# A change to a kernel

A Trainium2 kernel in raw Bass. Each change is traced through the code before it is run; then its result is given, and at the end why.

## The inputs

From the reference program:

~~~python
kernel_name = 'mk_adj_preln_d2_adj_512_702b9b'
_drawn_inputs = setup_inputs
def setup_inputs(seed: int = 0):
    np.random.seed(seed)
    _w = jnp.asarray
    def _rec_inputs():
        import jax
        import jax.numpy as jnp
        _gk = jax.random.key(seed)
        x = -0.0002928 + 1 * jax.random.normal(jax.random.fold_in(_gk, 1), (4096, 512), jnp.float32)
        _w = (1.0 + jnp.arange(4096, dtype=jnp.float32)) ** -0.5
        _w = _w / _w.mean()
        _pij = jnp.clip(0.00195312 * _w[:, None] * _w[None, :], 0.0, 1.0)
        _a = jax.random.uniform(jax.random.fold_in(_gk, 2), (4096, 4096)) < _pij
        _af = _a.astype(jnp.float32)
        adj = _af
        return x, adj
    x, adj = _rec_inputs()
    def _L0_gnn_setup():
        import jax, jax.numpy as jnp
        import numpy as np
        N = 8192
        D_IN = 512
        D_OUT = 512
        NEG_BIG = -9000000000000000.0
        key = jax.random.key(seed)
        kx, ka, kw, kb, kn, ke = jax.random.split(key, 6)
        x = jax.random.normal(kx, (N, D_IN), dtype=jnp.float32)
        adj = (jax.random.uniform(ka, (N, N)) > 0.9).astype(jnp.float32)
        stdv = 1.0 / np.sqrt(D_OUT)
        weight = jax.random.uniform(kw, (D_IN, D_OUT), minval=-stdv, maxval=stdv, dtype=jnp.float32)
        bias = jax.random.uniform(kb, (D_OUT,), minval=-stdv, maxval=stdv, dtype=jnp.float32)
        node_w = jax.random.uniform(kn, (D_IN, 1), minval=-1.0, maxval=1.0, dtype=jnp.float32)
        stdv_e = 1.0 / np.sqrt(D_IN)
        edge_w = jax.random.uniform(ke, (D_IN, D_IN), minval=-stdv_e, maxval=stdv_e, dtype=jnp.float32)
        return {'x': x, 'adj': adj, 'weight': weight, 'bias': bias, 'node_w': node_w, 'edge_w': edge_w}
    _L0_gnn_all = _L0_gnn_setup()
    _L0_gnn_in = {k: v for k, v in _L0_gnn_all.items() if k in ('weight', 'bias', 'node_w', 'edge_w', )}
    del _L0_gnn_all
    def _L1_gnn_setup():
        import jax, jax.numpy as jnp
        import numpy as np
        key = jax.random.key(seed)
        k1, k2, k3 = jax.random.split(key, 3)
        N, D_in, D_out = (8192, 512, 512)
        features = jax.random.normal(k1, (N, D_in), dtype=jnp.float32)
        adj = jax.random.uniform(k2, (N, N), dtype=jnp.float32)
        limit = float(np.sqrt(6.0 / (D_in + D_out)))
        weight = jax.random.uniform(k3, (D_in, D_out), dtype=jnp.float32, minval=-limit, maxval=limit)
        return {'features': features, 'adj': adj, 'weight': weight}
    _L1_gnn_all = _L1_gnn_setup()
    _L1_gnn_in = {k: v for k, v in _L1_gnn_all.items() if k in ('weight', )}
    del _L1_gnn_all
    return {
        "x": x,
        "adj": adj,
        "L0_gnn_weight": _L0_gnn_in["weight"],
        "L0_gnn_bias": _L0_gnn_in["bias"],
        "L0_gnn_node_w": _L0_gnn_in["node_w"],
        "L0_gnn_edge_w": _L0_gnn_in["edge_w"],
        "L1_gnn_weight": _L1_gnn_in["weight"],
    }
def setup_inputs(seed=0):
    import zlib
    import numpy as np
    out = dict(_drawn_inputs(seed))
    spreads = {}
    factors = {'L0_gnn_weight': 29.767, 'L0_gnn_node_w': 28.863, 'L0_gnn_edge_w': 35.327}
    for name, (base, spread) in spreads.items():
        noise = np.random.default_rng([zlib.crc32(name.encode()), seed]).standard_normal(out[name].shape)
        drawn = base * np.exp(spread * noise) if base else spread * noise
        out[name] = jnp.asarray(drawn.astype(out[name].dtype))
    for name, factor in factors.items():
        out[name] = (out[name] * factor).astype(out[name].dtype)
    return out
~~~

## The kernel

This version passes the check below. Parts that the changes do not touch are left out, as marked.

~~~python
from contextlib import ExitStack
import concourse.bass as bass
from concourse import mybir
import numpy as np
P = 128
N, D = 4096, 512
TILES = N // P
KD = D // P
CW = 512
CHUNKS = N // CW
BPC = CW // P
GT = 4
GROUPS = TILES // GT
EPS = 1e-5
NEG_BIG = -9000000000000000.0
H_SCALE = 64.0
W_SCALE = 64.0
G_SCALE = 8.0
S_SCALE = 16.0
P_SCALE = 256.0
Y_SCALE = 64.0
# ... lines 22 to 25 left out
class Row:
    def __init__(self, R, s, par):
        self.R, self.s, self.par = R, s, par
        self.tile = s * 2 + (SUPER * R + par)
        self.last = isinstance(s, int) and self.tile == TILES - 1
# ... lines 31 to 47 left out
def wait_from(engine, semaphore, value):
    if isinstance(value, int) and value <= 0:
        return
    engine.wait_ge(semaphore, value)
def build_program(nc, x, adj, weight, bias, node_w, edge_w, weight1, out):
    f32, f16 = mybir.dt.float32, mybir.dt.float16
    ALU, ACT, AX = mybir.AluOpType, mybir.ActivationFunctionType, mybir.AxisListType
    adj_16_dram = nc.dram_tensor("adj_16_scratch", (TILES, P, 2 * N), f16, kind="Internal").ap()[:, :, 0:N]
    y_dram = nc.dram_tensor("y_scratch", (TILES, P, 2, D), f16, kind="Internal").ap()
    scores_dram = nc.dram_tensor("scores_scratch", (TILES, P, N), f32, kind="Internal").ap()
    x1_dram = nc.dram_tensor("x1_scratch", (TILES, P, D), f32, kind="Internal").ap()
# ... lines 59 to 62 left out
    with ExitStack() as ctx:
        def sb(name, shape, dt):
            return ctx.enter_context(nc.sbuf_tensor(name, shape, dt))
        def sem(name):
            return ctx.enter_context(nc.semaphore(name))
        gT_hi = sb("gT_hi", [P, KD, N], f16)
        gT_lo = sb("gT_lo", [P, KD, N], f16)
        s_hi = sb("s_hi", [P, TILES, D], f16)
        s_lo = sb("s_lo", [P, TILES, D], f16)
        probs = sb("probs", [P, N], f32)
        adj_sb = sb("adj_sb", [P, 2, N], f32)
        w1_hl = sb("w1_hl", [P, 2, KD, D], f16)
        shared = sb("shared", [P, 8192], f16)
        g_cur = sb("g_cur", [P, 2, KD, P], f16)
        x_sb = sb("x_sb", [P, D], f32)
        scoresT_sb = sb("scoresT_sb", [P, 2, BPC, P], f32)
        loaded = sb("loaded", [P, 2, CW], f32)
        h1_sb = sb("h1_sb", [P, D], f32)
        h1T = sb("h1T", [P, 2, KD, P], f16)
# ... lines 82 to 92 stand in the diff
        node_neg = sb("node_neg", [P, 1], f32)
# ... lines 94 to 99 stand in the diff
        rough = sb("rough", [P, GT], f32)
        newton = sb("newton", [P, GT], f32)
        rstd = sb("rstd", [P, GT], f32)
        chunk_max = sb("chunk_max", [P, CHUNKS], f32)
        row_max = sb("row_max", [P, 1], f32)
        neg_max = sb("neg_max", [P, 1], f32)
        chunk_sum = sb("chunk_sum", [P, 2, CHUNKS], f32)
        row_sum = sb("row_sum", [P, 1], f32)
# ... lines 108 to 113 left out
        edge_hl = shared[:, 0:4096].rearrange("p (h k n) -> p h k n", h=2, k=KD)
        w_hl = shared[:, 4096:8192].rearrange("p (h k n) -> p h k n", h=2, k=KD)
        hT = probs[:, :].bitcast(f16).rearrange("p (s h k n) -> p s h k n", s=2, h=2, k=KD)
        xg = adj_sb[:, 0, :].rearrange("p (s t d) -> p s t d", s=2, t=GT)
        hg = adj_sb[:, 1, :].rearrange("p (s t d) -> p s t d", s=2, t=GT)
        stage_edge = s_lo[:, 24:32, :].rearrange("p a b -> p (a b)").bitcast(f32)
        stage_w = s_hi[:, 24:32, :].rearrange("p a b -> p (a b)").bitcast(f32)
# ... lines 121 to 126 left out
        y_hi = gT_hi[:, :, :].rearrange("p k n -> p (k n)").rearrange("p (j d) -> p j d", d=D)
        y_lo = gT_lo[:, :, :].rearrange("p k n -> p (k n)").rearrange("p (j d) -> p j d", d=D)
        adjT_grp = [adj_sb[:, :, :].rearrange("p s n -> p (s n)").bitcast(f16).rearrange("p (t n) -> p t n", t=GT),
                    s_hi[:, :, :].rearrange("p j d -> p (j d)").rearrange("p (t n) -> p t n", t=GT)]
        x1_grp = probs[:, :].rearrange("p (s t d) -> p s t d", s=2, t=GT)
        out_grp = s_lo[:, :, :].rearrange("p j d -> p (j d)").bitcast(f32).rearrange(
            "p (s t d) -> p s t d", s=4, t=GT)
        exact_adj = adj_sb[:, 0, :]
        exact_adjT = adj_sb[:, 1, :]
        exact_y = [s_hi[:, :, :].rearrange("p j d -> p (j d)").bitcast(f32).rearrange("p (j d) -> p j d", d=D),
                   s_lo[:, :, :].rearrange("p j d -> p (j d)").bitcast(f32).rearrange("p (j d) -> p j d", d=D)]
        exact_x1, exact_out = probs[:, 0:D], probs[:, D:2 * D]
        banks = ctx.enter_context(nc.psum_tensor("banks", [P, 8, 512], f32))
# ... lines 140 to 146 stand in the diff
        h1T_ps = y_ps = banks[:, 6, :]
        scoresT_ps = banks[:, 7, :]
        ident_made = sem("ident_made")
        ones_made = sem("ones_made")
        edge_in = sem("edge_in")
        weight_in = sem("weight_in")
        w1_in = sem("w1_in")
        node_in = sem("node_in")
        bias_in = sem("bias_in")
        w_hi_made = sem("w_hi_made")
        w_lo_made = sem("w_lo_made")
        xg_in = [sem("xg_in0"), sem("xg_in1")]
        stats_made = sem("stats_made")
        var_made = sem("var_made")
        rough_made = sem("rough_made")
        h_made = sem("h_made")
        hT_done = sem("hT_done")
        hT_hi_made = sem("hT_hi_made")
        hT_lo_made = sem("hT_lo_made")
        g_done = sem("g_done")
        g_hi_made = sem("g_hi_made")
        g_lo_made = sem("g_lo_made")
# ... lines 169 to 175 stand in the diff
        node_exp_made = sem("node_exp_made")
        node_total_done = sem("node_total_done")
        adj_in = [[sem("adj_in00"), sem("adj_in01")], [sem("adj_in10"), sem("adj_in11")]]
        x_in = sem("x_in")
        xb_made = sem("xb_made")
        g_cur_made = sem("g_cur_made")
        penalty_made = sem("penalty_made")
        score_done = sem("score_done")
# ... lines 184 to 233 left out
        def steps(engine, step, unroll_last=False, before=None):
# ... lines 235 to 251 left out
        def parts(i, row):
            if isinstance(i, int):
                return row is not None, 1 <= i <= TILES, i >= 2
            return True, True, True
        @block.sync
        def _(sp):
            sp.dma_start(xg[:, 0], x_groups[0]).then_inc(xg_in[0], 16)
            sp.dma_start(stage_edge.rearrange("p (k n) -> p k n", k=KD),
                         edge_w.rearrange("(k p) n -> p k n", p=P)).then_inc(edge_in, 16)
# ... lines 261 to 268 stand in the diff
            with sp.Fori(0, (GROUPS - 2) // 2) as s:
                for half_ in range(2):
                    g = s * 2 + half_
                    sp.wait_ge(h_made, g * GT + GT)
                    sp.dma_start(xg[:, half_], x_groups[bass.ds(g + 2, 1)].rearrange("o p t d -> (o p) t d")
                                 ).then_inc(xg_in[half_], 16)
            def load_adj(i, slot, hf):
                cols = slice(hf * N // 2, (hf + 1) * N // 2)
                sp.dma_start(adj_sb[:, slot, cols], adj_tiles[bass.ds(i, 1), :, cols].rearrange("o p n -> (o p) n")
                             ).then_inc(adj_in[slot][hf], 16)
            def load_x(i):
                sp.dma_start(x_sb[:, :], x_tiles[bass.ds(i, 1)].rearrange("o p d -> (o p) d")).then_inc(x_in, 16)
# ... lines 281 to 284 left out
            def load_scores(row, c):
                i = row.tile
                sp.wait_ge(masked, i * CHUNKS + (c - 1 if c >= 2 else 0))
                sp.dma_start(loaded[:, row.loaded_slot(c), :],
                             scores_dram[bass.ds(i, 1), :, c * CW:(c + 1) * CW].rearrange("o p n -> (o p) n")
                             ).then_inc(loaded_in[row.loaded_slot(c)], 16)
            def store_scoresT(row, c):
                slot = row.moved_slot(c)
                sp.wait_ge(scoresT_made, row.moved0 + c - row.R)
                sp.dma_start(scores_dram[c * BPC:(c + 1) * BPC, :, bass.ds(row.tile * P, P)].rearrange("b p n -> p b n"),
                             scoresT_sb[:, slot]).then_inc(scoresT_out[slot], 16)
            def store_y(y):
                sp.wait_ge(y_lo_made, y + 1)
                sp.dma_start(y_dram[bass.ds(y, 1)].rearrange("o p h d -> (o p) h d"), y_out[:, :, :]).then_inc(y_stored, 16)
            def store_adj_16(i, pair):
                sp.wait_ge(adj_16_made, i * CHUNKS + 2 * pair + 2)
                sp.dma_start(adj_16_dram[bass.ds(i, 1), :, pair * 2 * CW:(pair + 1) * 2 * CW].rearrange("o p n -> (o p) n"),
# ... lines 302 to 310 left out
            def load_y_early(j):
                for hl, to in ((0, y_hi), (1, y_lo)):
                    sp.dma_start(to[:, j, :], y_dram[j, :, hl, :]).then_inc(y_in_early, 16)
            def step(i, row=None):
                scores, products, layer1 = parts(i, row)
                R = row.R if row else 0
                if layer1:
                    sp.wait_ge(x1_made, i - 1)
                    sp.dma_start(x1_dram[bass.ds(i - 2, 1)].rearrange("o p d -> (o p) d"), x_sb[:, :]).then_inc(x1_out, 16)
                if scores and not products:
                    sp.wait_ge(hT_done, GROUPS * KD)
                    load_adj(1, 1, 0)
                    load_adj(1, 1, 1)
                for c in range(2, CHUNKS):
                    if scores and products and not row.last and c in (4, 7):
                        sp.wait_ge(probs_made, i * CHUNKS - (4 if c == 4 else 0))
                        load_adj(i + 1, 1 - row.par, 0 if c == 4 else 1)
                    if scores and c < R:
                        load_scores(row, c)
                    if scores and R == SUPERS - 1 and not row.last:
                        for n in (0, 1) if c == 2 else (c - 1,):
# ... lines 332 to 340 left out
                if scores and not row.last:
# ... lines 342 to 350 left out
            def load_adjT(G, t, slot, arrived):
                sp.dma_start_transpose(adjT_grp[slot][:, t].rearrange("p (j n) -> p j n", n=P),
                                       adj_16_dram[bass.ds(G * GT + t, 1)].rearrange("o p n -> (o p) n")).then_inc(arrived, 16)
            def load_x1(G, slot):
                sp.dma_start(x1_grp[:, slot], x1_dram[bass.ds(G * GT, GT)].rearrange("t p d -> p t d")).then_inc(x1_in[slot], 16)
# ... lines 356 to 378 left out
            def group(G, slot, ahead):
                for t in range(GT):
                    if ahead:
# ... lines 382 to 384 left out
                    sp.dma_start(out_tiles[bass.ds(G * GT + t, 1)].rearrange("o p d -> (o p) d"),
                                 out_grp[:, slot, t]).then_inc(out_stored[slot], 16)
                if ahead:
                    load_x1(G + 2, slot)
            with sp.Fori(0, GROUPS // 2 - 1) as s:
                group(s * 2, 0, True)
                group(s * 2 + 1, 1, True)
            group(GROUPS - 2, 0, False)
            group(GROUPS - 1, 1, False)
            for sl in range(2):
                sp.wait_ge(out_stored[sl], GROUPS // 2 * GT * 16)
            sp.wait_ge(odd_count_made, 1)
            with sp.If(sp.value_load(odd_count[0:1, 0:1]) > 0):
                with sp.Fori(0, TILES) as i:
                    sp.wait_ge(exact_adjT_done, i * CHUNKS)
                    sp.dma_start(exact_adj, adj_tiles[bass.ds(i, 1)].rearrange("o p n -> (o p) n")).then_inc(exact_adj_in, 16)
                    sp.wait_ge(exact_stored, i * 16)
                    sp.dma_start(exact_x1, x1_dram[bass.ds(i, 1)].rearrange("o p d -> (o p) d")).then_inc(exact_x1_in, 16)
                    sp.wait_ge(exact_out_made, i + 1)
                    sp.dma_start(out_tiles[bass.ds(i, 1)].rearrange("o p d -> (o p) d"), exact_out).then_inc(exact_stored, 16)
                sp.wait_ge(exact_stored, TILES * 16)
            with sp.Else():
                sp.wait_ge(odd_count_made, 1)
        @block.gpsimd
        def _(pool):
            nc.gpsimd.memset(ident[:, :], 0.0).then_inc(ident_made, 1)
# ... lines 411 to 418 stand in the diff
            with pool.Fori(0, GROUPS) as g:
                pool.wait_ge(var_made, g + 1)
                nc.gpsimd.tensor_tensor(rough[:, :], var_eps[:, :], half[:, :], ALU.pow).then_inc(rough_made, 1)
            pool.wait_ge(bias_in, 16)
            def copy_g(i):
                for hl, src in ((0, gT_hi), (1, gT_lo)):
                    nc.gpsimd.tensor_copy(g_cur[:, hl], src[:, :, bass.ds(i * P, P)]).then_inc(g_cur_made, 1)
            pool.wait_ge(g_lo_made, GROUPS * KD)
            pool.wait_ge(g_hi_made, GROUPS * KD)
            copy_g(0)
            def cast_adj(i, par, chunks):
                for c in chunks:
                    slot = c // 2 % 2
                    if c % 4 == 0:
                        pool.wait_ge(adj_in[par][c // 4], (i - par) * 8 + 16)
                    if c % 2 == 0:
                        wait_from(pool, adj_16_out[slot], (i * 2 + c // 4) * 16)
# ... lines 436 to 442 stand in the diff
                par = row.par if row else 0
                if scores:
                    cast_adj(i, par, range(1, 4))
                if layer1:
                    pool.wait_ge(var_made, i - 1 + GROUPS)
                    nc.gpsimd.tensor_tensor(rough[:, 0:1], var_eps[:, 0:1], half[:, 0:1], ALU.pow).then_inc(rough_made, 1)
                if scores:
# ... lines 450 to 453 left out
                if scores and not row.last:
                    cast_adj(i + 1, 1 - par, [0])
                    pool.wait_ge(score_done, row.computed0 + CHUNKS - row.R)
                    copy_g(i + 1)
            steps(pool, step, unroll_last=True)
            step(TILES)
            step(TILES + 1)
        @block.scalar
        def _(act):
            def hi_of_weight(to, src, arrived):
# ... lines 464 to 490 stand in the diff
            project(GROUPS - 1, 1, False)
            def exp_chunk(c, par):
                piece = probs[:, c * CW:(c + 1) * CW]
                nc.scalar.activation(piece, piece, ACT.Exp, bias=neg_max[:, :], scale=1.0 / E_SCALE,
                                     accum_out=chunk_sum[:, par, c:c + 1]).then_inc(exp_made, 1)
            def copy_scoresT(row, c):
                act.wait_ge(scoresT_done, row.moved0 + c - row.R)
# ... lines 498 to 501 left out
            def pT_hi_of(tile, c):
# ... lines 503 to 505 left out
                nc.scalar.activation(pT_hi[:, c % 2].rearrange("p b n -> p (b n)"), pT_ps[c % 2], ACT.Copy,
                                     scale=P_SCALE).then_inc(pT_hi_made, 1)
            def step(i, row=None):
                scores, products, layer1 = parts(i, row)
                par = row.par if row else 0
                first = isinstance(i, int) and i == 0
                for c in range(CHUNKS):
# ... lines 513 to 516 left out
                    if scores and c > row.R:
                        act.wait_ge(masked, i * CHUNKS + c + 1)
                        wait_from(act, scoresT_done, row.moved0 + c - row.R - 2)
                        nc.scalar.activation(raw[:, row.moved_slot(c), :], score_ps[row.score_bank(c)],
                                             ACT.Copy).then_inc(raw_made, 1)
                    if scores and c > row.R + 1:
                        copy_scoresT(row, c - 1)
                    if layer1 and c == 6:
# ... lines 525 to 532 stand in the diff
                    for c in range(AHEAD):
                        exp_chunk(c, par)
                    if row.R < CHUNKS - 1:
                        copy_scoresT(row, CHUNKS - 1)
                if layer1:
                    act.wait_ge(y_done, i - 1)
                    if scores:
                        wait_from(act, y_stored, (i - 2) * 16)
                    nc.scalar.activation(y_out[:, 0] if scores else y_hi[:, i - 2], y_ps, ACT.Copy,
                                         scale=Y_SCALE / (H_SCALE * W_SCALE)).then_inc(y_hi_made, 1)
# ... lines 543 to 547 left out
            def group(G, slot):
                for t in range(GT):
                    act.wait_ge(z_done, G * GT + t + 1)
                    nc.scalar.activation(out_grp[:, slot, t], banks[:, slot * GT + t, :], ACT.Relu,
                                         scale=1.0 / Y_SCALE).then_inc(relu_made, 1)
            group(0, 0)
            group(1, 1)
            with act.Fori(1, GROUPS // 2) as s:
# ... lines 556 to 559 left out
            with act.If(act.value_load(odd_count[0:1, 0:1]) > 0):
                with act.Fori(0, TILES) as i:
                    for c in range(CHUNKS):
# ... lines 563 to 565 left out
                        nc.scalar.activation(exact_adjT[:, c * CW:(c + 1) * CW], banks[:, c % 2, :],
# ... lines 567 to 569 left out
                    nc.scalar.activation(exact_out, banks[:, 2, :], ACT.Relu, scale=1.0 / Y_SCALE).then_inc(exact_relu_made, 1)
# ... lines 571 to 573 left out
        def _(dve):
            def lo_of(to, src, scale, hi, made):
                nc.vector.scalar_tensor_tensor(out=to, in0=src, scalar=scale, in1=hi,
                                               op0=ALU.mult, op1=ALU.subtract).then_inc(made, 1)
            def newton_step(n, width):
                nc.vector.tensor_tensor(newton[:, 0:width], rough[:, 0:width], rough[:, 0:width], ALU.mult).then_inc(stats_made, 1)
                dve.wait_ge(stats_made, n + 1)
                nc.vector.tensor_tensor(newton[:, 0:width], newton[:, 0:width], var_eps[:, 0:width], ALU.mult).then_inc(stats_made, 1)
                dve.wait_ge(stats_made, n + 2)
                nc.vector.tensor_scalar(newton[:, 0:width], newton[:, 0:width], -0.5 * H_SCALE, 1.5 * H_SCALE,
                                        ALU.mult, ALU.add).then_inc(stats_made, 1)
                dve.wait_ge(stats_made, n + 3)
                nc.vector.tensor_tensor(rstd[:, 0:width], newton[:, 0:width], rough[:, 0:width], ALU.mult).then_inc(stats_made, 1)
                dve.wait_ge(stats_made, n + 4)
            GROUP_STATS = GT + 1 + 4
# ... lines 589 to 622 stand in the diff
                    tile = bass.ds(g * GT + t, 1)
# ... lines 624 to 662 stand in the diff
            def make_penalty(i, c, par):
                if c % 4 == 0:
                    dve.wait_ge(adj_in[par][c // 4], (i - par) * 8 + 16)
                wait_from(dve, odd_made, i * CHUNKS + c - 1)
                nc.vector.tensor_scalar(penalty[:, c % 2], adj_sb[:, par, c * CW:(c + 1) * CW], 0.0,
                                        NEG_BIG * E_SCALE, ALU.is_le, ALU.mult).then_inc(penalty_made, 1)
            def times_adj(i, c, par):
                dve.wait_ge(exp_made, i * CHUNKS + c + 1)
                piece = probs[:, c * CW:(c + 1) * CW]
                nc.vector.tensor_tensor(piece, piece, adj_sb[:, par, c * CW:(c + 1) * CW], ALU.mult).then_inc(probs_made, 1)
# ... lines 673 to 679 left out
            def compare_adj(i, c, par):
                dve.wait_ge(adj_16_made, i * CHUNKS + c + 1)
                dve.wait_ge(masked, i * CHUNKS + c + 1)
                nc.vector.scalar_tensor_tensor(out=penalty[:, c % 2], in0=adj_sb[:, par, c * CW:(c + 1) * CW], scalar=1.0,
                                               in1=adj_16[:, c // 2 % 2, c % 2 * CW:(c % 2 + 1) * CW], op0=ALU.mult, op1=ALU.not_equal,
                                               accum_out=odd_chunk[:, c:c + 1]).then_inc(odd_made, 1)
            def pT_lo_of(tile, c):
                dve.wait_ge(pT_hi_made, tile * CHUNKS + c + 1)
                lo_of(pT_lo[:, c % 2].rearrange("p b n -> p (b n)"), pT_ps[c % 2], P_SCALE,
                      pT_hi[:, c % 2].rearrange("p b n -> p (b n)"), pT_lo_made)
            STATS0 = GROUPS * GROUP_STATS
            TILE_STATS = 2 + 4
            def step(i, row=None):
                scores, products, layer1 = parts(i, row)
                par = row.par if row else 0
                first = isinstance(i, int) and i == 0
                last = isinstance(i, int) and i == TILES
                if scores:
                    make_penalty(i, 0, par)
                if last:
                    dve.wait_ge(odd_tile_made, TILES)
                    nc.vector.tensor_reduce(out=odd_row[:, :], in_=odd_tile[:, :], axis=AX.X, op=ALU.add).then_inc(odd_row_made, 1)
                for c in range(CHUNKS):
                    if layer1 and c == 2:
                        dve.wait_ge(stats_made, STATS0 + (i - 2) * TILE_STATS + 1)
# ... lines 705 to 708 left out
                    if layer1 and c == 1:
                        dve.wait_ge(x1_made, i - 1)
                        nc.vector.bn_stats(stats[:, 0, :], x_sb[:, :]).then_inc(stats_made, 1)
                    if layer1 and c == 2:
                        nc.vector.bn_aggr(moments[:, 0, :], stats[:, 0, :]).then_inc(stats_made, 1)
# ... lines 714 to 718 left out
                    if scores:
                        source = loaded[:, row.loaded_slot(c), :] if c < row.R else score_ps[row.score_bank(c)]
# ... lines 721 to 725 left out
                    if layer1 and c == 2:
                        base = STATS0 + (i - 2) * TILE_STATS
                        dve.wait_ge(stats_made, base + 2)
                        nc.vector.tensor_scalar(var_eps[:, 0:1], moments[:, 0, 1:2], EPS, None, ALU.add).then_inc(var_made, 1)
                    if layer1 and c == 3:
                        base = STATS0 + (i - 2) * TILE_STATS
                        dve.wait_ge(rough_made, i - 1 + GROUPS)
                        newton_step(base + 2, 1)
                        wait_from(dve, h1T_done, i - 2)
                        nc.vector.tensor_scalar(h1_sb[:, :], x_sb[:, :], moments[:, 0, 0:1], rstd[:, 0:1],
                                                ALU.subtract, ALU.mult).then_inc(h1_made, 1)
                    if layer1 and c == 6:
                        dve.wait_ge(h1T_hi_made, i - 1)
                        nc.vector.scalar_tensor_tensor(out=h1T[:, 1].rearrange("p k n -> p (k n)"), in0=h1T_ps, scalar=0.0,
                                                       in1=h1T[:, 0].rearrange("p k n -> p (k n)"),
                                                       op0=ALU.max, op1=ALU.subtract).then_inc(h1T_lo_made, 1)
                    if first and c == 2:
# ... lines 743 to 755 stand in the diff
                    dve.wait_ge(masked, i * CHUNKS + CHUNKS)
                    nc.vector.tensor_reduce(out=row_max[:, :], in_=chunk_max[:, :], axis=AX.X, op=ALU.max).then_inc(max_step, 1)
                    dve.wait_ge(max_step, i * 2 + 1)
                    nc.vector.tensor_scalar(neg_max[:, :], row_max[:, :], -1.0 / E_SCALE, None, ALU.mult).then_inc(max_step, 1)
                    for c in range(AHEAD):
                        times_adj(i, c, par)
                    compare_adj(i, CHUNKS - 1, par)
                if layer1:
                    dve.wait_ge(y_hi_made, i - 1)
                    lo_of(y_out[:, 1] if scores else y_lo[:, i - 2], y_ps, Y_SCALE / (H_SCALE * W_SCALE),
                          y_out[:, 0] if scores else y_hi[:, i - 2], y_lo_made)
# ... lines 767 to 773 stand in the diff
                    dve.wait_ge(sum_step, base + 2)
                    nc.vector.tensor_tensor(row_fac[:, :], row_rec[:, :], node_att[:, bass.ds(i - 1, 1)], ALU.mult).then_inc(sum_step, 1)
                if scores:
                    pT_lo_of(i, 0)
                    dve.wait_ge(odd_made, i * CHUNKS + CHUNKS)
                    nc.vector.tensor_reduce(out=odd_tile[:, bass.ds(i, 1)], in_=odd_chunk[:, :], axis=AX.X,
                                            op=ALU.add).then_inc(odd_tile_made, 1)
                if products:
                    dve.wait_ge(sum_step, base + 3)
                    dve.wait_ge(xb_made, i)
                    dve.wait_ge(att_done, i * CHUNKS)
                    nc.vector.scalar_tensor_tensor(out=x_sb[:, :], in0=att_ps[1 - par], scalar=row_fac[:, :], in1=x_sb[:, :],
                                                   op0=ALU.mult, op1=ALU.add).then_inc(x1_made, 1)
# ... lines 787 to 789 left out
            with dve.Fori(0, GROUPS // 2) as s:
# ... lines 791 to 797 left out
            with dve.If(dve.value_load(odd_count[0:1, 0:1]) > 0):
                dve.wait_ge(z_done, TILES)
                for sl in range(2):
                    dve.wait_ge(out_stored[sl], GROUPS // 2 * GT * 16)
                for h in range(2):
                    rows = slice(h * TILES // 2, (h + 1) * TILES // 2)
                    nc.vector.tensor_tensor(exact_y[h], y_hi[:, rows, :], y_lo[:, rows, :], ALU.add).then_inc(exact_y_made, 1)
# ... lines 805 to 807 left out
                    nc.vector.tensor_tensor(exact_out, exact_out, exact_x1, ALU.add).then_inc(exact_out_made, 1)
            with dve.Else():
                dve.wait_ge(odd_count_made, 1)
        @block.tensor
        def _(pe):
            def product(bank, stationary, moving, done):
                for k in range(KD):
                    for n, (a, b) in enumerate(((0, 0), (0, 1), (1, 0))):
# ... lines 816 to 851 stand in the diff
            project(0, 0, True)
            with pe.Fori(0, (GROUPS - 2) // 2) as s:
                project(s * 2 + 1, 1, True)
                project(s * 2 + 2, 0, True)
            project(GROUPS - 1, 1, False)
            def transpose_scores(row, c):
                m = row.moved0 + c - row.R - 1
                pe.wait_ge(raw_made, m + 1)
                wait_from(pe, scoresT_made, m)
                transposed(scoresT_ps, lambda b: raw[:, row.moved_slot(c), b * P:(b + 1) * P], scoresT_done)
            def transpose_h1(tile):
                pe.wait_ge(h1_made, tile + 1)
                wait_from(pe, y_lo_made, tile)
                transposed(h1T_ps, lambda k: h1_sb[:, k * P:(k + 1) * P], h1T_done)
# ... lines 866 to 873 left out
            def add_products(i, c, par):
# ... lines 875 to 878 left out
                for b in range(BPC):
                    j = c * BPC + b
                    for m, (pT, s) in enumerate(((pT_hi, s_hi), (pT_hi, s_lo), (pT_lo, s_hi))):
                        last = nc.tensor.matmul(att_ps[1 - par], pT[:, c % 2, b, :], s[:, j, :], start=(j == 0 and m == 0),
                                                stop=(j == TILES - 1 and m == 2))
                last.then_inc(att_done, 1)
            def step(i, row=None):
                scores, products, layer1 = parts(i, row)
                par = row.par if row else 0
                first = isinstance(i, int) and i == 0
                last = isinstance(i, int) and i == TILES
                for c in range(CHUNKS):
# ... lines 891 to 902 left out
                    if layer1 and c == 5:
                        if last:
# ... lines 905 to 908 left out
                    if first and c == 0:
                        pe.wait_ge(node_step, 2)
                        nc.tensor.matmul(y_ps[:, 0:P], node_row[:, :], ident[:, :], start=True, stop=True).then_inc(node_row_done, 1)
                    if last and c == 2:
# ... lines 913 to 915 left out
                    if first and c == 5:
# ... lines 917 to 929 left out
            def add_rows(slot, t, blocks):
                for j in blocks:
                    for m, y in enumerate((y_hi, y_lo)):
                        last = nc.tensor.matmul(banks[:, slot * GT + t, :], adjT_grp[slot][:, t, j * P:(j + 1) * P],
                                                y[:, j, :], start=(j == 0 and m == 0), stop=(j == TILES - 1 and m == 1))
                if blocks[-1] == TILES - 1:
                    last.then_inc(z_done, 1)
# ... lines 937 to 954 left out
            with pe.Fori(1, GROUPS // 2) as s:
# ... lines 956 to 961 left out
            with pe.If(pe.value_load(odd_count[0:1, 0:1]) > 0):
                pe.wait_ge(relu_made, TILES)
                pe.wait_ge(exact_y_made, 2)
                with pe.Fori(0, TILES) as i:
                    for c in range(CHUNKS):
# ... lines 967 to 970 left out
                        transposed(banks[:, c % 2, :], lambda b: exact_adj[:, c * CW + b * P:c * CW + (b + 1) * P],
# ... lines 972 to 974 left out
                    for j in range(TILES):
                        last = nc.tensor.matmul(banks[:, 2, :], exact_adjT[:, j * P:(j + 1) * P],
                                                exact_y[j // (TILES // 2)][:, j % (TILES // 2), :],
                                                start=(j == 0), stop=(j == TILES - 1))
                    last.then_inc(exact_z_done, 1)
# ... lines 980 to 982 left out
def kernel(**inputs):
# ... lines 984 to 991 left out
    out = nc.dram_tensor("out", (N, D), mybir.dt.float32, kind="ExternalOutput").ap()
# ... lines 993 to 995 left out
~~~

## The check

Each version is built for the chip and then run in the instruction-level simulator with its race detector on. The run must end, and the outputs must be finite and agree with the reference within bounds. A version can fail by a data race, a semaphore race, a deadlock, NaN or inf, wrong values, a read of memory that it has not written, or a refusal by the build. The simulator fills memory that was never written with NaN and refuses most reads of bytes that still belong to an earlier tile.

## Change 1, to the kernel above

~~~diff
--- before.py
+++ after.py
@@ -82,11 +82,8 @@
         y_out = sb("y_out", [P, 2, D], f16)
         bias_sb = sb("bias_sb", [P, D], f32)
         ident = sb("ident", [P, P], f32)
-        ident_16 = sb("ident_16", [P, P], f16)
         ones = sb("ones", [P, P], f32)
         half = sb("half", [P, GT], f32)
-        node_f = sb("node_f", [P, KD], f32)
-        node_hl = sb("node_hl", [P, 2, KD], f16)
         logits = sb("logits", [P, TILES], f32)
         node_att = sb("node_att", [P, TILES], f32)
         node_col = sb("node_col", [P, 1], f32)
@@ -94,6 +91,8 @@
         node_sum = sb("node_sum", [P, 1], f32)
         node_rec = sb("node_rec", [P, 1], f32)
         node_row = loaded[:, 0, 0:P]
+        node_products = loaded[:, 1, :]
+        node_w_sb = h1_sb
         stats = sb("stats", [P, GT, 6], f32)
         moments = sb("moments", [P, GT, 2], f32)
         var_eps = sb("var_eps", [P, GT], f32)
@@ -140,7 +139,6 @@
         hT_ps = [banks[:, b, :] for b in (0, 1)]
         g_ps = [banks[:, b, :] for b in (2, 3)]
         s_ps = [banks[:, b, :] for b in (4, 5)]
-        node_ps = banks[:, 6, :]
         score_ps = [banks[:, b, :] for b in (0, 1)]
         pT_ps = [banks[:, b, :] for b in (2, 3)]
         att_ps = [banks[:, b, :] for b in (4, 5)]
@@ -169,7 +167,6 @@
         s_done = sem("s_done")
         s_hi_made = sem("s_hi_made")
         s_lo_made = sem("s_lo_made")
-        node_done = sem("node_done")
         logits_made = sem("logits_made")
         node_step = sem("node_step")
         node_row_done = sem("node_row_done")
@@ -261,8 +258,7 @@
             sp.dma_start(xg[:, 1], x_groups[1]).then_inc(xg_in[1], 16)
             sp.dma_start(stage_w.rearrange("p (k n) -> p k n", k=KD),
                          weight.rearrange("(k p) n -> p k n", p=P)).then_inc(weight_in, 16)
-            with nc.allow_non_contiguous_dma(reason="512 words, once"):
-                sp.dma_start(node_f[:, :], node_w.rearrange("(k p) o -> p (k o)", p=P)).then_inc(node_in, 16)
+            sp.dma_start(node_w_sb[:, :], node_w.rearrange("n o -> o n").to_broadcast((P, D))).then_inc(node_in, 16)
             sp.dma_start(stage_w1.rearrange("p (k n) -> p k n", k=KD),
                          weight1.rearrange("(k p) n -> p k n", p=P)).then_inc(w1_in, 16)
             sp.dma_start(bias_sb[:, :], bias.rearrange("(o n) -> o n", o=1).to_broadcast((P, D))).then_inc(bias_in, 16)
@@ -411,8 +407,6 @@
             pool.wait_ge(ident_made, 1)
             nc.gpsimd.affine_select(out=ident[:, :], in_=ident[:, :], compare_op=ALU.not_equal, fill=1.0,
                                     base=0, pattern=[[-1, P]], channel_multiplier=1).then_inc(ident_made, 1)
-            pool.wait_ge(ident_made, 2)
-            nc.gpsimd.tensor_copy(ident_16[:, :], ident[:, :]).then_inc(ident_made, 1)
             nc.gpsimd.memset(half[:, :], -0.5).then_inc(ones_made, 1)
             nc.gpsimd.memset(ones[:, :], 1.0).then_inc(ones_made, 1)
             pool.wait_ge(ones_made, 2)
@@ -436,7 +430,7 @@
                     wait_from(pool, odd_made, i * CHUNKS + c - 3)
                     nc.gpsimd.tensor_tensor(adj_16[:, slot, c % 2 * CW:(c % 2 + 1) * CW], adj_sb[:, par, c * CW:(c + 1) * CW],
                                             ones[:, 0:1].to_broadcast((P, CW)), ALU.mult).then_inc(adj_16_made, 1)
-            pool.wait_ge(node_done, GROUPS)
+            pool.wait_ge(s_done, TILES)
             cast_adj(0, 0, [0])
             def step(i, row=None):
                 scores, products, layer1 = parts(i, row)
@@ -464,27 +458,29 @@
                 act.wait_ge(arrived, 16)
                 nc.scalar.activation(to, src, ACT.Copy, scale=W_SCALE).then_inc(w_hi_made, 1)
             hi_of_weight(edge_hl[:, 0].rearrange("p k n -> p (k n)"), stage_edge, edge_in)
-            hi_of_weight(w_hl[:, 0].rearrange("p k n -> p (k n)"), stage_w, weight_in)
-            hi_of_weight(node_hl[:, 0], node_f[:, :], node_in)
             def hT_hi(g, k, slot):
                 act.wait_ge(hT_done, g * KD + k + 1)
-                wait_from(act, node_done, g - 1)
+                wait_from(act, s_done, (g - 1) * GT)
                 nc.scalar.activation(hT[:, slot, 0, k], hT_ps[k % 2], ACT.Relu).then_inc(hT_hi_made, 1)
             def project(g, slot, ahead):
+                first = isinstance(g, int) and g == 0
                 for m in range(KD):
-                    if ahead:
+                    if ahead and not first:
                         hT_hi(g + 1, m, 1 - slot)
                     act.wait_ge(g_done, g * KD + m + 1)
                     nc.scalar.activation(gT_hi[:, m, bass.ds(g * CW, CW)], g_ps[m % 2], ACT.Copy,
                                          scale=G_SCALE / (H_SCALE * W_SCALE)).then_inc(g_hi_made, 1)
                 for t in range(GT):
+                    if first:
+                        hT_hi(1, t, 1)
                     act.wait_ge(s_done, g * GT + t + 1)
                     nc.scalar.activation(s_hi[:, bass.ds(g * GT + t, 1)].rearrange("p o d -> p (o d)"), s_ps[t % 2],
                                          ACT.Copy, scale=S_SCALE / (H_SCALE * W_SCALE)).then_inc(s_hi_made, 1)
             for k in range(KD):
                 hT_hi(0, k, 0)
+            hi_of_weight(w_hl[:, 0].rearrange("p k n -> p (k n)"), stage_w, weight_in)
+            project(0, 0, True)
             hi_of_weight(w1_hl[:, 0].rearrange("p k n -> p (k n)"), stage_w1, w1_in)
-            project(0, 0, True)
             with act.Fori(0, (GROUPS - 2) // 2) as s:
                 project(s * 2 + 1, 1, True)
                 project(s * 2 + 2, 0, True)
@@ -525,8 +521,8 @@
                         act.wait_ge(h1T_done, i - 1)
                         nc.scalar.activation(h1T[:, 0].rearrange("p k n -> p (k n)"), h1T_ps, ACT.Relu).then_inc(h1T_hi_made, 1)
                     if first and c == 4:
-                        act.wait_ge(node_step, 3)
-                        nc.scalar.activation(node_att[:, :], logits[:, :], ACT.Exp, bias=node_neg[:, :],
+                        act.wait_ge(node_step, 4)
+                        nc.scalar.activation(node_att[:, :], logits[:, :], ACT.Exp, bias=node_neg[:, :], scale=1.0 / H_SCALE,
                                              accum_out=node_sum[:, :]).then_inc(node_exp_made, 1)
                 if scores:
                     act.wait_ge(max_step, i * 2 + 2)
@@ -589,34 +585,53 @@
             def gather_stats(g, slot):
                 for t in range(GT):
                     nc.vector.bn_stats(stats[:, t, :], xg[:, slot, t]).then_inc(stats_made, 1)
-            def normalise(g, slot):
-                base = g * GROUP_STATS
+            def gather_variances(g):
                 for t in range(GT):
                     last = nc.vector.bn_aggr(moments[:, t, :], stats[:, t, :])
                 last.then_inc(stats_made, 1)
-                dve.wait_ge(stats_made, base + GT + 1)
+                dve.wait_ge(stats_made, g * GROUP_STATS + GT + 1)
                 nc.vector.tensor_scalar(var_eps[:, :], moments[:, :, 1], EPS, None, ALU.add).then_inc(var_made, 1)
+            def normalise(g, slot):
                 dve.wait_ge(rough_made, g + 1)
-                newton_step(base + GT + 1, GT)
+                newton_step(g * GROUP_STATS + GT + 1, GT)
                 for t in range(GT):
                     nc.vector.tensor_scalar(hg[:, slot, t], xg[:, slot, t], moments[:, t, 0:1], rstd[:, t:t + 1],
                                             ALU.subtract, ALU.mult).then_inc(h_made, 1)
+            def add_logits(g, slot, t):
+                wait_from(dve, logits_made, g * GT + t)
+                nc.vector.scalar_tensor_tensor(out=node_products, in0=hg[:, slot, t], scalar=0.0, in1=node_w_sb[:, :],
+                                               op0=ALU.max, op1=ALU.mult,
+                                               accum_out=logits[:, bass.ds(g * GT + t, 1)]).then_inc(logits_made, 1)
             def hT_lo(g, k, slot):
                 dve.wait_ge(hT_hi_made, g * KD + k + 1)
                 nc.vector.scalar_tensor_tensor(out=hT[:, slot, 1, k], in0=hT_ps[k % 2], scalar=0.0, in1=hT[:, slot, 0, k],
                                                op0=ALU.max, op1=ALU.subtract).then_inc(hT_lo_made, 1)
             def project(g, slot, ahead, x_count):
+                first = isinstance(g, int) and g == 0
                 for m in range(KD):
-                    if ahead:
+                    if ahead and not first:
                         hT_lo(g + 1, m, 1 - slot)
                     dve.wait_ge(g_hi_made, g * KD + m + 1)
                     cols = bass.ds(g * CW, CW)
                     lo_of(gT_lo[:, m, cols], g_ps[m % 2], G_SCALE / (H_SCALE * W_SCALE), gT_hi[:, m, cols], g_lo_made)
+                    if first and m == 0:
+                        dve.wait_ge(stats_made, GROUP_STATS + GT)
+                        gather_variances(1)
+                    if first and m == 1:
+                        normalise(1, 1)
+                    if first and m == 2:
+                        dve.wait_ge(node_in, 16)
+                        for t in range(GT):
+                            add_logits(0, 0, t)
+                    if not first:
+                        add_logits(g, slot, m)
                 if x_count is not None:
                     dve.wait_ge(xg_in[slot], x_count)
                     dve.wait_ge(hT_done, g * KD + KD)
                     gather_stats(g + 2, slot)
                 for t in range(GT):
+                    if first:
+                        hT_lo(1, t, 1)
                     if t == 0 and x_count is not None:
                         dve.wait_ge(stats_made, (g + 2) * GROUP_STATS + GT)
                     dve.wait_ge(s_hi_made, g * GT + t + 1)
@@ -624,39 +639,36 @@
                     lo_of(s_lo[:, tile].rearrange("p o d -> p (o d)"), s_ps[t % 2], S_SCALE / (H_SCALE * W_SCALE),
                           s_hi[:, tile].rearrange("p o d -> p (o d)"), s_lo_made)
                     if t == 0 and x_count is not None:
+                        gather_variances(g + 2)
+                    if t == 1 and x_count is not None:
                         normalise(g + 2, slot)
-                dve.wait_ge(node_done, g + 1)
-                nc.vector.tensor_scalar(logits[:, bass.ds(g * GT, GT)], node_ps[:, 0:GT], 1.0 / (H_SCALE * W_SCALE), None,
-                                        ALU.mult).then_inc(logits_made, 1)
             dve.wait_ge(ones_made, 2)
             dve.wait_ge(xg_in[0], 16)
             gather_stats(0, 0)
-            dve.wait_ge(stats_made, 0 * GROUP_STATS + GT)
+            dve.wait_ge(stats_made, GT)
+            gather_variances(0)
             normalise(0, 0)
             dve.wait_ge(w_hi_made, 1)
             lo_of(edge_hl[:, 1].rearrange("p k n -> p (k n)"), stage_edge, W_SCALE,
                   edge_hl[:, 0].rearrange("p k n -> p (k n)"), w_lo_made)
             for k in range(KD):
                 hT_lo(0, k, 0)
-            dve.wait_ge(w_hi_made, 3)
+            dve.wait_ge(xg_in[1], 16)
+            gather_stats(1, 1)
+            dve.wait_ge(w_hi_made, 2)
             lo_of(w_hl[:, 1].rearrange("p k n -> p (k n)"), stage_w, W_SCALE,
                   w_hl[:, 0].rearrange("p k n -> p (k n)"), w_lo_made)
-            lo_of(node_hl[:, 1], node_f[:, :], W_SCALE, node_hl[:, 0], w_lo_made)
-            dve.wait_ge(xg_in[1], 16)
-            gather_stats(1, 1)
-            dve.wait_ge(stats_made, 1 * GROUP_STATS + GT)
-            normalise(1, 1)
-            dve.wait_ge(w_hi_made, 4)
+            project(0, 0, True, 32)
+            dve.wait_ge(w_hi_made, 3)
             lo_of(w1_hl[:, 1].rearrange("p k n -> p (k n)"), stage_w1, W_SCALE,
                   w1_hl[:, 0].rearrange("p k n -> p (k n)"), w_lo_made)
-            project(0, 0, True, 32)
             with dve.Fori(0, (GROUPS - 4) // 2) as s:
                 project(s * 2 + 1, 1, True, s * 16 + 32)
                 project(s * 2 + 2, 0, True, s * 16 + 48)
             project(GROUPS - 3, 1, True, GROUPS // 2 * 16)
             project(GROUPS - 2, 0, True, None)
             project(GROUPS - 1, 1, False, None)
-            dve.wait_ge(logits_made, GROUPS)
+            dve.wait_ge(logits_made, TILES)
             nc.vector.tensor_reduce(out=node_col[:, :], in_=logits[:, :], axis=AX.X, op=ALU.max).then_inc(node_step, 1)
             dve.wait_ge(node_step, 1)
             nc.vector.tensor_scalar(node_row[:, :], ones[:, :], node_col[:, :], None, ALU.mult).then_inc(node_step, 1)
@@ -743,13 +755,15 @@
                         dve.wait_ge(node_row_done, 1)
                         nc.vector.tensor_reduce(out=node_neg[:, :], in_=y_ps[:, 0:P], axis=AX.X, op=ALU.max,
                                                 negate=True).then_inc(node_step, 1)
+                        dve.wait_ge(node_step, 3)
+                        nc.vector.tensor_scalar(node_neg[:, :], node_neg[:, :], 1.0 / H_SCALE, None, ALU.mult).then_inc(node_step, 1)
                     if last and c == 3:
                         dve.wait_ge(odd_total_done, 1)
                         nc.vector.tensor_scalar(odd_count[:, :], y_ps[:, 0:1], 1.0, None, ALU.mult).then_inc(odd_count_made, 1)
                     if first and c == 6:
                         dve.wait_ge(node_total_done, 1)
                         nc.vector.reciprocal(node_rec[:, :], y_ps[:, 0:1]).then_inc(node_step, 1)
-                        dve.wait_ge(node_step, 4)
+                        dve.wait_ge(node_step, 5)
                         nc.vector.tensor_scalar(node_att[:, :], node_att[:, :], node_rec[:, :], 1.0 / (P_SCALE * S_SCALE),
                                                 ALU.mult, ALU.mult).then_inc(node_step, 1)
                 if scores:
@@ -767,7 +781,7 @@
                 if products:
                     base = (i - 1) * 3
                     if isinstance(i, int) and i == 1:
-                        dve.wait_ge(node_step, 5)
+                        dve.wait_ge(node_step, 6)
                     nc.vector.reduce_sum(out=row_sum[:, :], in_=chunk_sum[:, 1 - par, :], axis=AX.X).then_inc(sum_step, 1)
                     dve.wait_ge(sum_step, base + 1)
                     nc.vector.reciprocal(row_rec[:, :], row_sum[:, :]).then_inc(sum_step, 1)
@@ -816,36 +830,33 @@
                         last = nc.tensor.matmul(bank, stationary(a, k), moving(b, k), start=(k == 0 and n == 0),
                                                 stop=(k == KD - 1 and n == 2))
                 last.then_inc(done, 1)
-            def transposed(bank, block_of, done, identity=ident):
+            def transposed(bank, block_of, done):
                 for b in range(BPC):
-                    last = nc.tensor.transpose(bank[:, b * P:(b + 1) * P], block_of(b), identity[:, :])
+                    last = nc.tensor.transpose(bank[:, b * P:(b + 1) * P], block_of(b), ident[:, :])
                 last.then_inc(done, 1)
             def transpose_h(g, k, slot):
                 pe.wait_ge(h_made, g * GT + GT)
                 wait_from(pe, hT_lo_made, g * KD + k - 1)
                 transposed(hT_ps[k % 2], lambda t: hg[:, slot, t, k * P:(k + 1) * P], hT_done)
             def project(g, slot, ahead):
+                first = isinstance(g, int) and g == 0
                 for m in range(KD):
-                    if ahead:
+                    if ahead and not first:
                         transpose_h(g + 1, m, 1 - slot)
                     if m == 0:
                         pe.wait_ge(hT_lo_made, g * KD + KD)
                     wait_from(pe, g_lo_made, g * KD + m - 1)
                     product(g_ps[m % 2], lambda a, k: edge_hl[:, a, k, m * P:(m + 1) * P],
                             lambda b, k: hT[:, slot, b, k, :], g_done)
-                if isinstance(g, int) and g == 0:
-                    pe.wait_ge(w_lo_made, 3)
-                wait_from(pe, logits_made, g)
+                if first:
+                    pe.wait_ge(w_lo_made, 2)
                 for t in range(GT):
+                    if first:
+                        transpose_h(1, t, 1)
                     wait_from(pe, s_lo_made, g * GT + t - 1)
                     rows = slice(t * P, (t + 1) * P)
                     product(s_ps[t % 2], lambda a, k: hT[:, slot, a, k, rows], lambda b, k: w_hl[:, b, k, :], s_done)
-                    for k in range(KD):
-                        for n, (a, b) in enumerate(((0, 0), (0, 1), (1, 0))):
-                            last = nc.tensor.matmul(node_ps[:, t:t + 1], hT[:, slot, a, k, rows], node_hl[:, b, k:k + 1],
-                                                    start=(k == 0 and n == 0), stop=(k == KD - 1 and n == 2))
-                last.then_inc(node_done, 1)
-            pe.wait_ge(ident_made, 3)
+            pe.wait_ge(ident_made, 2)
             for k in range(KD):
                 transpose_h(0, k, 0)
             pe.wait_ge(w_lo_made, 1)
~~~

### Trace

**Step 1. Hunks in order.**
- Buffers: `ident_16`, `node_f`, `node_hl` go. `node_products = loaded[:, 1, :]` and `node_w_sb = h1_sb` are added, both [128, 512] f32 aliases.
- PSUM: `node_ps` (bank 6) goes. Semaphore `node_done` goes.
- Sync: `node_w` is broadcast into `node_w_sb`, `node_in` +16.
- Pool: the `ident_16` copy goes (`ident_made` ends at 2); the wait before `cast_adj(0, 0, [0])` becomes `s_done` TILES.
- Scalar: the weight casts are reordered, `w_hi_made` totals 3; `hT_hi` is guarded by `s_done`; group 1's `hT_hi` moves into project(0)'s second loop; the node Exp waits `node_step` 4 with `scale=1.0 / H_SCALE`.
- Vector: `normalise` is split into `gather_variances` and `normalise`; `add_logits` reads `hg` and `node_w_sb`, writes `node_products` and `logits`; `logits_made` ends at TILES; `w_lo_made` totals 3; a `node_neg` rescale shifts the `node_step` counts.
- Tensor: node matmuls go; transposes of group 1 move; waits are `w_lo_made` 2 and `ident_made` 2.

**Step 2. Are the logits the same quantity?** `rstd` carries H_SCALE through `-0.5 * H_SCALE, 1.5 * H_SCALE`, so `hg` is 64 times the normalised value. `op0=ALU.max, op1=ALU.mult` with `accum_out` gives 64 times the logit. `node_neg` is first the negated maximum of those, then multiplied by 1/64; Exp applies 1/64 to `logits`. The scales agree. `node_step` runs 1 column max, 2 `node_row`, 3 negated max, 4 rescale, 5 reciprocal, 6 `node_att`; printed waits are 1, 2, 3, 4, 5, 6. Consistent.

**Step 3. Do the statistics counts hold?** GROUP_STATS is 9. Group 0: 4 `bn_stats`, aggregate to 5, Newton to 9. `gather_stats(1, 1)` brings 13, the value of `dve.wait_ge(stats_made, GROUP_STATS + GT)`. Aggregate 14, Newton 18 at m = 1. `gather_stats(2)` brings 22 = 2·9+4. Middle trip g = 3: gathering group 5 starts from 45, ends 49 = 5·9+4. The counts match. `moments` is overwritten by `gather_variances(2)` at t = 0 of project(0), after `hT_lo(1, 0, 1)`, which waits `hT_hi_made` 5, which needs `hT_done` 5, which needs `h_made` 8. The readers of `moments` are finished there.

**Step 4. Can project(0) lock up?** Tensor runs four g products, then `transpose_h(1, t, 1)` needing `h_made` 8. Vector supplies that at m = 1, after Pool's second pow, released by `var_made` 2 at m = 0. Scalar supplies `g_hi_made` before reaching `hT_hi(1, t, 1)`. At t = 0 Tensor needs `hT_lo_made` 3, already 4. Vector's wait for `xg_in[0]` 32 needs a Sync load released by `h_made` 4. Scalar's w1 cast is after project(0), and Vector's `w_hi_made` 3 wait is after its own project(0). No cycle among printed lines.

**Step 5. Is `hT` safe with the new guard?** `hT_hi(g)` overwrites the slot of group g−2. `wait_from(act, s_done, (g - 1) * GT)` requires 4 products for each of groups 0 to g−2. For g = 2 that is 4, group 0 complete; for g = 7 it is 24, groups 0 to 5. The g products come earlier on Tensor, and the Trainium skill (TensorE) says MATMULs complete in program order. This closes.

**Step 6. `node_products`, `node_w_sb`, removed waits.** Each `add_logits` waits for `logits_made` g·4+t, so writes to `node_products` are ordered. Later writes to `loaded` slot 1 come from `load_scores`, only for c < R and behind `masked`, a Vector-side count. `node_w_sb` is filled by DMA behind `node_in` 16, waited before the first `add_logits`; `h1_sb` is next written in layer 1. Both operands are f32 in SBUF at partition 0, so the quadrants agree. Whether a left-out line still waits for `w_lo_made` 4, or where `stage_w1` lies, is not printed.

**Step 7. Who writes `hg` before and after `add_logits`?** Before: `normalise` on the same engine. For g = 0, `hT_lo(0, k, 0)` carries `h_made` 4 back through Tensor and Scalar; for g = 7, `hT_lo(7, m, 1)` in project(6) does so. The first read is ordered.

Overwriting by `normalise(g + 2, slot)` is a later Vector instruction. It follows `add_logits(g, slot, 3)` with several Vector operations and waits between. No direct `logits_made` wait stands there; this is a lesser suspicion.

After the last group, `hg` is `adj_sb[:, 1, :]`, and `load_adj` with slot 1 writes exactly those bytes. Half 0 is columns 0 to 2047, `hg` slot 0 (4·512 floats); half 1 is slot 1.

**Step 8. What holds that load back?** In Sync's step 0: `sp.wait_ge(hT_done, GROUPS * KD)`, then `load_adj(1, 1, 0)` and `load_adj(1, 1, 1)`. `hT_done` counts Tensor's transposes: 32 means group 7's last transpose has read `hg`. That covered all the former late readers of `hg`. Now Vector reads it too.

Tracing the end: Tensor's `transpose_h(7, 3, 1)` is in project(6) at m = 3 and waits `hT_lo_made` 7·4+3−1 = 30, the completion of Vector's `hT_lo(7, 1, 1)`. So `hT_done` can reach 32 with Vector only past m = 1 of project(6), up to Tensor's own preceding work. `add_logits(7, 1, 0..3)` come in Vector's project(7), after every s product of group 6 and after `g_hi_made` 29 and up. Those g products come on Tensor strictly after `transpose_h(7, 3)`.

So the Sync load of half 1 into `hg` slot 1 is released before Vector issues any of the four reads of group 7. `add_logits(6, 0, 3)` on slot 0 is likewise behind `g_hi_made` 28, whose product follows the last transpose on Tensor, so half 0 is exposed too.

**Step 9. Does another wait order them?** Sync's printed waits before that point are `h_made` counts, the last for reloading `xg`; `h_made` 32 is reached in project(5). Nothing printed on Sync waits `logits_made`, `node_step` or `s_lo_made` before step 0's loads. Lines 281 to 284 are left out and are not relied on. Vector's later `adj_in` wait orders only its own reads of the new adjacency. The DMA runs on its own engines, and the Trainium skill (architecture) says that engines synchronise only through semaphores.

**Step 10. Consequence.** Tile 1's adjacency, zeros and ones, may replace group 7's normalised rows before the logits are formed. That would also give finite wrong logits, but the unordered DMA write and Vector read are detected at the access itself, ahead of any output comparison.

**Step 11. Weighing.** Counts, scales and liveness hold where printed. The guard `hT_done` on slot 1 of `adj_sb` no longer covers all readers of `hg`, on every schedule. A stale `w_lo_made` count in a left-out line would be a hang, but nothing shows it. The forecast is a data race between `load_adj(1, 1, ...)` and `add_logits` of the last groups.

Verdict before the run: it fails with a data race (chance of passing: 8 in 100).

### Result

The version failed with a data race.

~~~text
RaceCondition: Single-core race (core 0)
WRITE(adj_sb) without proper synchronization with prior op READ(adj_sb) which is DVE instruction #245, but this WRITE is only synchronized with DVE instructions through #243. The current op is SDMA packets on HWDGE queue of SP (qSPDynamicHW) engines 0,1,2,3,4,5,6,7,8,9,10,11,12,13,14,15 (#16 on engine 0).
Prior Instruction I-6237 : DVE TensorScalarPtr wait:S[logits_made]>=25 out=[dt.float32@loaded_set+512:[[1024, 128], [1, 512]], dt.float32@logits_set+25:[[32, 128], [1, 1]]] in=[dt.float32@adj_sb_set+4608:[[8192, 128], [1, 512]], 0, dt.float32@h1_sb_set:[[512, 128], [1, 512]]] op0=AluOpType.max reverse0=False op1=AluOpType.mult reverse1=False apply_transpose=False is_tensor_scalar_addr=False is_scalar_tensor_tensor=True is_tensor_tensor_scan=False negate_second_output=False  update:S[logits_made]++1
Current Instruction I-99 :  SP DMACopy wait:S[hT_done]>=32 out=[dt.float32@adj_sb_set+4096:[[8192, 128], [1, 2048]]] in=[dt.float32@in_adj_set+524288:[[4096, 128], [1, 2048]]] queue=qSPDynamicHW mode=Copy oob_is_err=True cce_op=AluOpType.bypass single_packet=False ant_dge_precooked=True  update:S[adj_in10]+=16
~~~

## Trying a fix

Step 8 found it: the load of `adj_sb` +4096 waits only for `hT_done` 32, which covers `hT_lo(7, 1, 1)`, Vector #243. Read #245, at +4608 behind `logits_made` 25, is `add_logits(6, 0, 1)`. The repair must make that load wait for every logit, `logits_made` TILES.

~~~diff
--- before.py
+++ after.py
@@ -316,4 +316,5 @@
                 if scores and not products:
                     sp.wait_ge(hT_done, GROUPS * KD)
+                    sp.wait_ge(logits_made, TILES)
                     load_adj(1, 1, 0)
                     load_adj(1, 1, 1)
~~~

Each `add_logits` adds one, so 32 covers every Vector read of `hg`, and `hT_done` still covers Tensor. Vector reaches 32 without tile 1's adjacency, because the `xg` loads precede this point on Sync; no cycle appears. No space is added. The remaining risk is a fault this one hid, such as a left-out wait for the former `w_lo_made` total of 4, or a left-out line about the aliased buffers. Chance of passing: 85 in 100.

The patched version passed the check.

The pass confirms that the added wait orders the reported pair in the simulator; the patched version was not run on a chip. It cures the fault. "must make that load wait for every logit" is too strong: `load_adj(1, 1, 0)` overwrites only group 6's rows, so `logits_made` 28 would do for it. `load_adj(1, 1, 1)` does need 32. The message gives #243 only as a number; that it is `hT_lo(7, 1, 1)` follows by counting back from #245 past the `lo_of` of m = 1.

## Why change 1 failed

Where engine instructions read bytes that are later reused, the waits (or explicit drains) that release the reuse must together imply that all those reads have completed. In the passing kernel `hT_done` did so: Tensor's transposes were the last printed readers of `hg`, and the node logits came from `hT`. Change 1 added Vector as a later reader.

A chip would be exposed too (not run): the Trainium skill's architecture page says engines synchronise only through semaphores, so adjacency values could replace rows still to be read.

The trace in hindsight. The forecast was right, and step 8 decided it.

One phrase of step 8 is false: "with Vector only past m = 1 of project(6)". Count 30 needs only `hT_lo(7, 1, 1)`, and the product at m = 2 needs only `g_lo_made` 25, the m = 0 cast; `lo_of` and `add_logits` of m = 1 may still be pending. The message names that very `add_logits`, which step 8 left out; it listed `add_logits(6, 0, 3)` and group 7.

Step 6 left open an unseen `w_lo_made` 4 wait and the place of `stage_w1`; the patched version's pass shows no failure from either in the simulator. Step 9 set lines 281 to 284 aside, and the message confirms that no wait there ordered the pair.

To carry over. When a change adds or moves a read of a buffer whose bytes are later reused, find the waits that release the reuse and check that together they imply completion of the new reader, not only of the old one.
